# A change to a kernel

A Trainium2 kernel in raw Bass. Each change is traced through the code before it is run; then its result is given, and at the end why.

## The inputs

From the reference program:

~~~python
kernel_name = 'mk_flamingo_gated_d1_seqx_r4_3ae2ac'
~~~

The reference program's inputs, by name, type and shape:

~~~text
x: float32 [8, 512, 256]
ctx_1024: float32 [8, 512, 256]
g_xattn: float32 [1]
g_ffn: float32 [1]
L0_xattn_Wq: float32 [256, 256]
L0_xattn_bq: float32 [256]
L0_xattn_Wk: float32 [256, 256]
L0_xattn_bk: float32 [256]
L0_xattn_Wv: float32 [256, 256]
L0_xattn_bv: float32 [256]
L0_xattn_Wo: float32 [256, 256]
L0_xattn_bo: float32 [256]
L0_ffn_clip_x: float32 [1]
L0_ffn_clip_down: float32 [1]
L0_ffn_w_gate: float32 [704, 256]
L0_ffn_w_up: float32 [704, 256]
L0_ffn_w_down: float32 [256, 704]
~~~

## The kernel

This version passes the check below. Parts that the changes do not touch are left out, as marked.

~~~python
from contextlib import ExitStack
import concourse.bass as bass
from concourse import mybir
F32 = mybir.dt.float32
BF16 = mybir.dt.bfloat16
I16 = mybir.dt.int16
ALU = mybir.AluOpType
ACT = mybir.ActivationFunctionType
AX = mybir.AxisListType
RMAX = bass.bass_isa.ReduceOp.max
P = 128
B, S, D, H = 8, 512, 256, 16
DK = D // H
NC = S // P
DC = D // P
CT = B * P
BANK = 512
I = 704
IC = (I + P - 1) // P
IL = I - (IC - 1) * P
EPS = 1e-5
QMAX = 127.0
# ... lines 23 to 36 left out
def copy_rows(sp, k_stack, q_stack, what, k_copied, q_copied):
    is_q, c, dst, src, n = what
# ... lines 39 to 49 left out
    for _ in range(count):
        nc.tensor.matmul(out, weights, moving, start=True, stop=True)
class Chain:
    def __init__(self, eng, sem):
        self.eng, self.sem, self.n = eng, sem, 0
    def __call__(self, ins):
        self.n += 1
        ins.then_inc(self.sem, 1)
        self.eng.wait_ge(self.sem, self.n)
KRING = 4
PARTS = 3
NT = NC * B
TB = 4
GB = 3
HALF = P // 2
def load_pair(sp, p, k_stack, q_stack, even, odd, both, loaded):
    def rows(stack, h):
        return stack[:, h, 0:HALF, :].rearrange("c p x -> p c x")
    if even is not None:
        sp.dma_start(even[0:HALF], rows(k_stack, 2 * p)).then_inc(loaded, 16)
    if both is not None:
        for j in range(2):
            sp.dma_start(both[j * HALF:(j + 1) * HALF], rows(q_stack, 2 * p + j)).then_inc(loaded, 16)
    if odd is not None:
        sp.dma_start(odd[HALF:P], rows(k_stack, 2 * p + 1)).then_inc(loaded, 16)
def prepare(nc, sem, x, ctx_in, wq, bq, wk, bk, wv, bv, wg, wu, wd, k_stack, q_stack, keep):
    wT, wd_T, w_scale, wd_row = keep["wT"], keep["wd_T"], keep["w_scale"], keep["wd_row"]
    stacked, vpad, xb, cb, drow, drq = (keep[n] for n in ("stacked", "vpad", "xb", "cb", "drow", "drq"))
    x_v = x.rearrange("b (c p) d -> c p b d", p=P)
    c_v = ctx_in.rearrange("b (c p) d -> c p b d", p=P)
    UB, PSLOTS = 3, 4
    with ExitStack() as es:
        def sb(name, shape, dt=F32):
            return es.enter_context(nc.sbuf_tensor(name, shape, dt))
        ident = sb("ident", [P, P])
        ident_b = sb("ident_b", [P, P], BF16)
# ... lines 86 to 95 left out
        wrow = sb("wrow", [P, 2 * IC, D])
        wrq = sb("wrq", [P, 2 * IC, D], BF16)
# ... lines 98 to 110 left out
        psT = es.enter_context(nc.psum_tensor("psT", [P, 2, BANK], F32))
# ... lines 112 to 120 left out
        TR = 2 * DC * 2
# ... lines 122 to 150 left out
        def written_before(u):
            for i in range(GB):
                yield i, 16 * WRITES * len(range(i, u, GB))
        with nc.Block() as block:
            @block.sync
            def _(sp):
# ... lines 157 to 164 left out
                for dst, src in ((bk_s, bk), (bq_s, bq)):
                    for dc in range(DC):
                        sp.dma_start(dst[:, dc:dc + 1], src[dc * P:(dc + 1) * P].rearrange("(h d o) -> d h o", d=DK, o=1),
                                     allow_slow_non_contiguous=True).then_inc(s["b_loaded"], 16)
                sp.dma_start(wv_s[:], wv.rearrange("(c p) n -> p c n", p=P)).then_inc(s["v_w_loaded"], 16)
                sp.dma_start(bv_s[:], bcast_rows(bv, D)).then_inc(s["v_w_loaded"], 16)
                load_ctx(1)
                load_x(1)
# ... lines 173 to 179 stand in the diff
                        sp.wait_ge(s["transposed"], TR * (c + 1))
                        load_ctx(c + 2)
                        load_x(c + 2)
                    for g in range(GROUPS):
                        m, dc = group(c, g)
# ... lines 185 to 194 left out
                        h0 = dc * (H // DC)
                        for r in written:
                            sp.dma_start(stack[c, h0:h0 + H // DC, r * DK:(r + 1) * DK, :].rearrange("h d x -> d h x"),
                                         parts[:, u % GB, plan[r], :]).then_inc(stacked[u % GB], 16)
                for i in range(GB):
                    sp.wait_ge(stacked[i], 16 * WRITES * len(range(i, NC * 2 * DC, GB)))
            @block.gpsimd
            def _(pool):
                pool.memset(ones[:], 1.0).then_inc(s["ones_set"], 1)
                add_identity(pool, ident[:], 1.0, s["id_f"])
                add_identity(pool, ident_b[:], 1.0, s["id_b"])
# ... lines 206 to 220 left out
            def _(pe):
                def turn(k):
                    c, w = k // TR, k % TR
                    if w < TR // 2:
                        src = cb
                        if w == 0:
                            pe.wait_ge(c_loaded[c % 2], 16 * (c // 2 + 1))
                    else:
                        src = xb
                        if w == TR // 2:
                            pe.wait_ge(s["xn_ready"], c + 1)
                    if k >= 2:
                        cc, ww = (k - 2) // TR, (k - 2) % TR
                        if ww < TR // 2:
                            pe.wait_ge(s["c_copied"], cc * TR // 2 + ww + 1)
                        else:
                            pe.wait_ge(s["x_copied"], cc * TR // 2 + ww - TR // 2 + 1)
                    dc, bg = w % (TR // 2) // 2, w % 2
                    for j in range(4):
                        last = nc.tensor.transpose(psT[:, k % 2, j * P:(j + 1) * P],
                                                   src[:, c % 2, bg * 4 + j, dc * P:(dc + 1) * P], ident[:])
                    last.then_inc(s["transposed"], 1)
                def project(c, i):
# ... lines 244 to 253 left out
                    for kc in range(DC):
                        last = nc.tensor.matmul(psP[:, u % PSLOTS, :], w_p[:, kc, dc * P:(dc + 1) * P],
                                                aT[:, kc, n * BANK:(n + 1) * BANK],
                                                start=kc == 0, stop=kc == DC - 1)
                    last.then_inc(s["projected"], 1)
                def project_v(v):
# ... lines 260 to 264 left out
                    for j in range(2):
                        b = 2 * b2 + j
                        for kc in range(DC):
                            last = nc.tensor.matmul(psV[:, v % 2, j * D:(j + 1) * D],
# ... lines 269 to 271 left out
                def turn_weights(t):
                    if t == 0:
                        pe.wait_ge(s["w_quantised"], 5)
                        pe.wait_ge(s["id_b"], 2)
                    if t >= 2:
# ... lines 277 to 291 stand in the diff
                pe.wait_ge(s["id_f"], 2)
                for k in range(TR // 2):
                    turn(k)
                for c in range(NC):
                    for i in range(UN):
                        project(c, i)
                        for k in turns(c, i):
                            turn(k)
# ... lines 300 to 310 left out
                for dc in range(DC):
                    last = nc.tensor.matmul(psT[:, 0, dc * P:(dc + 1) * P], ones[:], diag[:, dc, :], start=True, stop=True)
                last.then_inc(s["wd_row_ready"], 1)
            @block.scalar
            def _(act):
# ... lines 316 to 318 left out
                def copy_ctx(k):
# ... lines 320 to 322 left out
                        act.wait_ge(s["v_projected"], (c - 1) * B // 2)
                    act.wait_ge(s["transposed"], k + 1)
                    nc.scalar.activation(cT[:, c % 2, w // 2, (w % 2) * BANK:(w % 2 + 1) * BANK],
# ... lines 326 to 339 stand in the diff
                    act.wait_ge(s["rest_ready"], u + 1)
                    nc.scalar.activation(parts[:, g % GB, 1, n * BANK:(n + 1) * BANK], rest[:, u % UB, :],
                                         ACT.Copy).then_inc(s["part2_ready"], 1)
                act.wait_ge(s["ones_set"], 1)
                nc.scalar.activation(warm[:], ones[:, 0:B], ACT.Sqrt).then_inc(s["warmed"], 1)
                def permute(w_p, w_s, loaded):
                    act.wait_ge(s[loaded], 16)
                    nc.scalar.activation(w_p[:].rearrange("p c (e d h) -> p (c e) d h", e=DC, d=DK),
                                         w_s[:].rearrange("p c (e h d) -> p (c e) d h", e=DC, d=DK),
                                         ACT.Copy).then_inc(s["w_permuted"], 1)
# ... lines 350 to 354 left out
                for c in range(NC):
                    for i in range(UN):
                        (m, dc), n = group(c, i // 2), i % 2
# ... lines 358 to 361 left out
                        if g >= GB and n == 0:
                            act.wait_ge(stacked[g % GB], 16 * WRITES * (g // GB))
                        nc.scalar.activation(parts[:, g % GB, 0, n * BANK:(n + 1) * BANK], psP[:, u % PSLOTS, :],
                                             ACT.Identity, bias=bias[:, dc:dc + 1]).then_inc(s["part1_ready"], 1)
# ... lines 366 to 381 left out
                nc.scalar.activation(wd_row[:], psT[:, 0, 0:D], ACT.Copy).then_inc(s["w_stored"], 1)
            @block.vector
            def _(dve):
                step = Chain(dve, s["chain"])
# ... lines 386 to 395 left out
                def normalise(c):
# ... lines 397 to 399 left out
                    step(nc.vector.tensor_tensor(tmp[:], rstd[:], rstd[:], ALU.mult))
                    step(nc.vector.tensor_tensor(tmp[:], tmp[:], ve[:], ALU.mult))
                    step(nc.vector.tensor_scalar(tmp[:], tmp[:], -0.5, 1.5, ALU.mult, ALU.add))
                    step(nc.vector.tensor_tensor(rstd[:], rstd[:], tmp[:], ALU.mult))
# ... lines 404 to 407 left out
                def copy_x(k):
# ... lines 409 to 412 left out
                    nc.vector.tensor_copy(xT[:, c % 2, w // 2, (w % 2) * BANK:(w % 2 + 1) * BANK],
                                          psT[:, k % 2, :]).then_inc(s["x_copied"], 1)
                def store_v(v):
# ... lines 416 to 419 left out
                    for j in range(2):
                        last = nc.vector.tensor_tensor(
                            vpad[:, c, 2 * b2 + j, :].rearrange("p (r e d) -> p r e d", e=3, d=DK)[:, :, 0:3:2, :],
                            psV[:, v % 2, j * D:(j + 1) * D].rearrange("p (r e d) -> p r e d", e=2, d=DK),
                            bv_s[:].rearrange("p (r e d) -> p r e d", e=2, d=DK), ALU.add)
# ... lines 425 to 435 stand in the diff
                        last = nc.vector.tensor_reduce(w_max[0:rows, at:at + n], src, AX.X, ALU.max,
                                                       apply_absolute_value=True)
                        yield
                    wstep(last)
                    wstep(nc.vector.tensor_scalar(w_scale[:], w_max[:], 1.0 / QMAX, None, ALU.mult))
                    wstep(nc.vector.reciprocal(w_inv[:], w_scale[:]))
                    for src, _, at, rows, n in regions:
                        for j in range(n):
                            last = nc.vector.tensor_scalar(src[:, j, :], src[:, j, :], w_inv[0:rows, at + j:at + j + 1],
                                                           MAGIC, ALU.mult, ALU.add)
                            if j == 2:
                                yield
                        yield
# ... lines 449 to 455 stand in the diff
                        last = nc.vector.tensor_scalar(diag[:, dc, :], ident[:],
                                                       w_scale[:, 2 * IC + dc:2 * IC + dc + 1], None, ALU.mult)
# ... lines 458 to 462 left out
                for c in range(NC):
                    for i in range(UN):
                        (m, dc), n = group(c, i // 2), i % 2
# ... lines 466 to 468 left out
                        if u >= UB:
                            dve.wait_ge(s["part3_ready"], u - UB + 1)
                        nc.vector.scalar_tensor_tensor(
                            out=rest[:, u % UB, :], in0=psP[:, u % PSLOTS, :], scalar=(bk_s, bq_s)[m][:, dc:dc + 1],
                            in1=parts[:, g % GB, 0, n * BANK:(n + 1) * BANK], op0=ALU.add, op1=ALU.subtract
# ... lines 474 to 489 left out
def maxima(nc, sem, k_stack, q_stack, keep):
# ... lines 491 to 494 left out
    RING = 2
    COPIED = NC - 1
    COUPLES = H // 2
    with ExitStack() as es:
        def head_tile(name):
            return es.enter_context(nc.sbuf_tensor(name, [P, NC, CT], BF16))
# ... lines 501 to 503 left out
        copies = es.enter_context(nc.sbuf_tensor("copies", [P, RING, COPIED, LANES * S], BF16))
        high = es.enter_context(nc.sbuf_tensor("high", [P, NC, LANES * S], BF16))
# ... lines 506 to 509 left out
        with nc.Block() as block:
            @block.sync
            def _(sp):
# ... lines 513 to 530 left out
            def _(pe):
# ... lines 532 to 555 left out
            def _(pool):
                zeros = (k_odd[0], slice(0, HALF)), (k_even[1], slice(HALF, P)), (k_odd[1], slice(0, HALF))
                for n, (tile, rows) in enumerate(zeros):
                    if n:
                        pool.wait_ge(tiles_zeroed, n)
                    pool.memset(tile[rows], 0.0).then_inc(tiles_zeroed, 1)
            @block.scalar
            def _(act):
                for g in range(H * GROUPS):
                    if g > RING:
                        act.wait_ge(updated, g - RING)
                    for kc in range(COPIED):
                        act.wait_ge(scored, g * NC + (kc + 1))
                        dst = copies[:, g % RING, kc, :] if g else high[:, kc, :]
                        nc.scalar.activation(dst, ps[:, kc, :], ACT.Copy).then_inc(copied, 1)
            @block.vector
            def _(dve):
                for g in range(H * GROUPS):
# ... lines 574 to 583 left out
                    nc.vector.tensor_tensor(high[:, 0:COPIED, :], copies[:, g % RING], high[:, 0:COPIED, :], ALU.max
# ... lines 585 to 588 left out
def store_sums(sp, rows_out, out_s, stored, some=range(B)):
    for b in some:
        rows = slice(32 * (b % (B // 2)), 32 * (b % (B // 2) + 1))
        sp.dma_start(rows_out[:, :, b, :].rearrange("a (r p) q -> p (a r) q", p=32),
                     out_s[rows, :].rearrange("p (r b q) -> p r b q", b=2, q=P)[:, :, b // (B // 2), :]).then_inc(stored, 16)
def attend(nc, sem, k_stack, q_stack, out_parts, ffn_small, x_first, keep):
# ... lines 595 to 597 left out
    STEPS = NC * H
    ALL = NC * STEPS
    LAG = 20
    SLAG = 17
    RING = 22
# ... lines 603 to 609 stand in the diff
            return 2 if i % 4 == 3 else 3
        return 7 if i % 4 == 1 else 6
    def preset(n):
# ... lines 613 to 615 left out
    with ExitStack() as es:
        def sb(name, shape, dt=F32):
            return es.enter_context(nc.sbuf_tensor(name, shape, dt))
        e = sb("e", [P, RING // 2, QP, 2, B, 2])
# ... lines 620 to 623 left out
        ps = [es.enter_context(nc.psum_tensor(f"ps_att{i}", [P, BANK], F32)) for i in range(SCORES)]
        recip_v = es.enter_context(nc.psum_tensor("recip_v", [P, BANK], F32))
        acc = es.enter_context(nc.psum_tensor("acc", [P, 4 * BANK], F32))
# ... lines 627 to 630 left out
        def e_at(g, b0, b1):
            slot = g % RING
            return e[:, slot // 2, :, slot % 2, b0:b1, :]
        def by_pairs(vec, n):
            return vec.rearrange("p (q a i) -> p q a i", a=1, i=2).to_broadcast([P, QP, n, 2])
        with nc.Block() as block:
            @block.sync
            def _(sp):
# ... lines 639 to 665 left out
                sp.dma_start(out_s[:, 0:D], bcast_rows(bo, D)).then_inc(bo_loaded, 16)
# ... lines 667 to 680 left out
            def _(pe):
# ... lines 682 to 739 left out
            def _(act):
                def gather(done):
                    act.wait_ge(multiplied, done)
                    nc.scalar.activation(out_s[:], acc[:], ACT.Copy).then_inc(gathered, 1)
                def chunk(qc, first):
                    for i in range(STEPS):
                        if not (first and i < RING):
                            act.wait_ge(multiplied, qc * STEPS + (i - RING + 1))
                        for half in range(2):
                            act.wait_ge(scored, qc * (2 * STEPS) + (2 * i + half + 1))
# ... lines 750 to 755 left out
                            if preset(n + SCORES):
                                act.wait_ge(exped, n + 1)
                                nc.scalar.activation(ps[n % SCORES][:].rearrange("p (b q) -> p b q", q=P),
                                                     shift_at(qc, (i + 1) // H).to_broadcast([P, HB, P]), ACT.Copy,
                                                     scale=-1.0).then_inc(shift_set, 1)
                        if i == LAG - 1 and not first:
                            if qc >= 2:
                                act.wait_ge(stored, 16 * B * (qc - 1))
                            else:
                                act.wait_ge(bo_split, BO_STEPS)
# ... lines 766 to 772 left out
            def _(pool):
                def split_bias():
                    step = Chain(pool, bo_split)
                    left, parts = out_s[:, 0:D], keep["bo_parts"]
                    mid, low = slice(32, 64), slice(64, 96)
                    pool.wait_ge(bo_loaded, 16)
                    step(nc.gpsimd.tensor_copy(parts[:], left[0:96]))
                    nc.gpsimd.tensor_tensor(left[mid], left[mid], parts[mid], ALU.subtract)
                    step(nc.gpsimd.tensor_tensor(left[low], left[low], parts[low], ALU.subtract))
                    nc.gpsimd.tensor_copy(parts[mid], left[mid])
# ... lines 783 to 789 stand in the diff
                        kc = i // H
                        if i % H == 0:
                            pool.wait_ge(recip_ready, qc * NC + (kc + 1))
                        share = pool_share(i, ending)
                        part = e_at(qc * STEPS + i, 0, share)
                        nc.gpsimd.tensor_tensor(part, part, by_pairs(recip[:, kc % 2, :], share), ALU.mult
# ... lines 796 to 800 left out
            def _(dve):
                def scale(g, ending=False):
                    kc = g % STEPS // H
                    share = pool_share(g, ending)
                    part = e_at(g, share, B)
                    nc.vector.tensor_tensor(part, part, by_pairs(recip_v[:, (kc % 2) * P:(kc % 2 + 1) * P], B - share),
                                            ALU.mult).then_inc(dve_scaled, 1)
                SUMS = PAIRS + 1
                def chunk(qc):
                    for i in range(STEPS):
# ... lines 811 to 822 left out
                        nc.vector.tensor_reduce(pair_sums[:, :, h // 2, :],
                                                e[:, g % RING // 2].rearrange("p q s b i -> p q i (s b)"), AX.X, ALU.add
                                                ).then_inc(sum_done, 1)
                        if h == H - 1:
                            dve.wait_ge(sum_done, region * SUMS + PAIRS)
                            nc.vector.tensor_reduce(summed[:].rearrange("p (q i) -> p q i", i=2),
                                                    pair_sums[:].rearrange("p q s i -> p q i s"), AX.X, ALU.add
# ... lines 830 to 843 left out
def ffn(nc, sem, x, out_parts, out, keep):
    wT, wd_T, w_scale, wd_row = keep["wT"], keep["wd_T"], keep["w_scale"], keep["wd_row"]
    wo_s, bo_parts, gates, oT, hs = keep["wo_s"], keep["bo_parts"], keep["gates"], keep["oT"], keep["hs"]
    x_v = x.rearrange("b (c p) d -> c p b d", p=P)
# ... lines 848 to 853 stand in the diff
        ident_f = sb("ident_f4", [P, P])
        minus_exp = sb("minus_exp", [P, 2])
        tanh_g = sb("tanh_g", [P, 2])
        clip = sb("clip", [P, 2])
        x2 = sb("x2", [P, NT, D])
        xn = sb("xn", [P, NT, D])
        xmax = sb("xmax", [P, NB])
# ... lines 861 to 867 stand in the diff
            "exp_ready", "tanh_ready", "ones_set", "y_scaled", "y_ready", "x2_ready", "shift_ready",
            "xn_ready", "var_ready", "root_ready", "xmax_ready", "xmax_all", "rounded", "xn_turned",
            "xqT_ready", "gu_ready", "sil_ready", "u_ready", "h_dve", "h_pool", "hmax_ready", "hmax_turned", "top_ready", "ones_row_set", "id_f", "hmax_all", "h_rounded",
            "hq_ready", "down_ready", "down_used", "sum_ready", "chain1", "chain2")}
# ... lines 872 to 874 left out
        psX = turning.enter_context(nc.psum_tensor("psX", [P, DC, BANK], F32))
        def turn(pe, n, m):
            if n >= NB:
                return
            if n:
                pe.wait_ge(s["rounded"], DC * (n - 1) + m + 1)
            for k in range(TB):
                last = nc.tensor.transpose(psX[:, m, k * P:(k + 1) * P], xn[:, n * TB + k, m * P:(m + 1) * P], ident_f[:])
            last.then_inc(s["xn_turned"], 1)
        with ExitStack() as e1:
            def sb1(name, shape, dt=F32):
                return e1.enter_context(nc.sbuf_tensor(name, shape, dt))
# ... lines 887 to 897 left out
            with nc.Block() as block:
                @block.sync
                def _(sp):
# ... lines 901 to 910 left out
                def _(pool):
# ... lines 912 to 924 left out
                def _(pe):
# ... lines 926 to 950 left out
                def _(act):
# ... lines 952 to 983 left out
                def _(dve):
                    step = Chain(dve, s["chain1"])
# ... lines 986 to 1013 left out
                    for c in range(NC):
# ... lines 1015 to 1019 left out
                        if c == NC - 1:
                            dve.wait_ge(s["exp_ready"], 1)
                            step(nc.vector.tensor_scalar(clip[:], minus_exp[:], 1.0, None, ALU.add))
                            step(nc.vector.reciprocal(clip[:], clip[:]))
                            scale_and_shift(c)
                        if c:
                            step(maximum(2 * c - 2))
                            step(maximum(2 * c - 1))
                    for k in range((NB - 1) * TB, NT):
                        ins = nc.vector.tensor_scalar(xn[:, k, :], x2[:, k, :], mv[:, k, 0:1], rstd[:, k:k + 1],
                                                      ALU.subtract, ALU.mult)
                    step(ins)
                    step(maximum(NB - 1))
                    step(maximum(NB - 2))
                    nc.vector.tensor_reduce(amax[:, 0:1], xmax[:], AX.X, ALU.max).then_inc(s["xmax_ready"], 1)
                    dve.wait_ge(s["xmax_all"], 1)
                    step(nc.vector.tensor_tensor(x_scale[:, 0:1], clip[:, 0:1], amax[:, 1:2], ALU.mult))
                    step(nc.vector.tensor_scalar(x_scale[:, 1:2], x_scale[:, 0:1], 1.0 / QMAX, None, ALU.mult))
# ... lines 1038 to 1045 stand in the diff
            sil = e2.enter_context(nc.sbuf_tensor("sil", [P, SB, BANK], F32))
            up = e2.enter_context(nc.sbuf_tensor("up", [P, 2, BANK], F32))
            ones_row = e2.enter_context(nc.sbuf_tensor("ones_row", [1, P], F32))
            top = e2.enter_context(nc.sbuf_tensor("top", [1, 1], F32))
# ... lines 1050 to 1066 stand in the diff
            with nc.Block() as block:
                @block.scalar
                def _(act):
                    def rounds(n, m):
                        if n >= NB:
                            return
                        if n >= 2 and m == 0:
                            act.wait_ge(s["xqT_ready"], n - 1)
                        act.wait_ge(s["xn_turned"], DC * n + m + 1)
                        nc.scalar.activation(xi[:, n % 2, m], psX[:, m], ACT.Copy, scale=x_scale[:, 2:3]
                                             ).then_inc(s["rounded"], 1)
# ... lines 1078 to 1135 stand in the diff
                    dve.wait_ge(s["hmax_all"], 1)
                    step(nc.vector.tensor_tensor(h_scale[:, 0:1], clip[:, 1:2], spread_max[:, 0:1], ALU.mult))
                    step(nc.vector.tensor_scalar(h_scale[:, 1:2], h_scale[:, 0:1], 1.0 / QMAX, None, ALU.mult))
                    step(nc.vector.reciprocal(h_scale[:, 2:3], h_scale[:, 1:2]))
                    step(nc.vector.tensor_scalar(row[:], wd_row[:], h_scale[:, 1:2], tanh_g[:, 1:2], ALU.mult, ALU.mult))
# ... lines 1141 to 1174 stand in the diff
                    pe.wait_ge(s["ones_row_set"], 1)
                    pe.wait_ge(s["hmax_ready"], 1)
                    nc.tensor.matmul(turned_max[0:1, 0:P], amax[:, 2:3], ident_f[:], start=True, stop=True
                                     ).then_inc(s["hmax_turned"], 1)
                    pe.wait_ge(s["top_ready"], 1)
                    nc.tensor.matmul(spread_max[:, 0:1], ones_row[:], top[:], start=True, stop=True
# ... lines 1181 to 1188 stand in the diff
                def _(act):
# ... lines 1190 to 1203 stand in the diff
                        if half == 0:
                            dve.wait_ge(s["down_ready"], n + 1)
                        t = slice(n * TB + HALF * half, n * TB + HALF * (half + 1))
                        nc.vector.tensor_tensor(
                            xn[:, t, :], psD[:, n % 4, half * BANK:(half + 1) * BANK].rearrange("p (t d) -> p t d", d=D),
                            row[:].rearrange("p (a d) -> p a d", a=1).to_broadcast([P, HALF, D]), ALU.mult
                        ).then_inc(s["down_used"], 1)
                    def summed(n, half):
                        dve.wait_ge(s["down_used"], 2 * n + half + 1)
# ... lines 1213 to 1223 stand in the diff
                            summed(n - 1, 0)
                            summed(n - 1, 1)
                    scaled(NB - 1, 0)
                    summed(NB - 1, 0)
                    scaled(NB - 1, 1)
                    summed(NB - 1, 1)
                @block.tensor
                def _(pe):
                    spin(nc, 6, psD[:, 3, 0:BANK], wd_T[:, 0, 0:P], wd_T[:, 0:2, :])
                    for n in range(NB):
                        pe.wait_ge(s["hq_ready"], n + 1)
# ... lines 1235 to 1244 stand in the diff
                    for n in range(NB):
                        for half in range(2):
                            sp.wait_ge(s["sum_ready"], 2 * n + half + 1)
                            c, b0 = n * TB // B, n * TB % B + 2 * half
                            t = n * TB + 2 * half
                            sp.dma_start(o_v[c, :, b0:b0 + 2, :], xn[:, t:t + 2, :]).then_inc(written, 16)
                    sp.wait_ge(written, 16 * 2 * NB)
def flamingo_block(nc, x, ctx_in, g_x, g_f, wq, bq, wk, bk, wv, bv, wo, bo, clip_x, clip_d, wg, wu, wd, out):
    k_stack = nc.dram_tensor("k_stack", [NC, H, P, CT], BF16, kind="Internal").ap()
    q_stack = nc.dram_tensor("q_stack", [NC, H, P, CT], BF16, kind="Internal").ap()
    out_parts = nc.dram_tensor("out_parts", [NC, D, B, P], F32, kind="Internal").ap()
    with ExitStack() as ctx:
        def sem(name):
            return ctx.enter_context(nc.semaphore(name))
        def sb(name, shape, dt):
            return ctx.enter_context(nc.sbuf_tensor(name, shape, dt))
        V_LEN = (H // 2) * 3 * DK
        sizes = (("qs", H * CT // 2), ("vpad", NC * B * V_LEN), ("ks", KRING * CT // 2), ("out_s", 4 * BANK))
        arena = sb("arena", [P, NT // TB * IC * BANK], F32)
        at, piece = 0, {}
        for name, size in sizes:
            piece[name] = arena[:, at:at + size]
            at += size
        assert at <= NT // TB * IC * BANK
        tokens = piece["qs"].rearrange("p (m i b d) -> p m i b d", m=2, i=2, d=D)
        keep = {
            "wT": sb("wT", [P, 2, DC, IC * P], BF16),
            "wd_T": sb("wd_T", [P, IC, D], BF16),
            "w_scale": sb("w_scale", [P, 2 * IC + DC], F32),
            "wd_row": sb("wd_row", [P, D], F32),
            "wo_s": sb("wo_s", [P, DC, D], F32),
            "bo_parts": sb("bo_parts", [PARTS * 32, D], BF16),
# ... lines 1277 to 1281 left out
            "xb": tokens[:, 0], "cb": tokens[:, 1],
            "drow": piece["out_s"][:, 0:DC * I].rearrange("p (c n) -> p c n", n=I),
            "drq": piece["ks"].bitcast(BF16)[:, 0:DC * I].rearrange("p (c n) -> p c n", n=I),
# ... lines 1285 to 1291 stand in the diff
            "small_loaded": sem("small_loaded"),
            "x_first": piece["ks"].rearrange("p (b d) -> p b d", d=D),
            "x_loaded": [sem(f"x_again{c}") for c in range(NC)],
            "stored": sem("stored"),
        }
        with ExitStack() as att:
            keep["shift"] = att.enter_context(nc.sbuf_tensor("shift", [P, NC, S], BF16))
            keep["minus"] = att.enter_context(nc.sbuf_tensor("minus", [P, P], BF16))
            keep["zero_w"] = att.enter_context(nc.sbuf_tensor("zero_w", [P, P], BF16))
            keep["stacked"] = [sem(f"stacked{i}") for i in range(GB)]
# ... lines 1302 to 1327 left out
~~~

## The check

Each version is built for the chip and then run in the instruction-level simulator with its race detector on. The run must end, and the outputs must be finite and agree with the reference within bounds. A version can fail by a data race, a semaphore race, a deadlock, NaN or inf, wrong values, a read of memory that it has not written, or a refusal by the build. The simulator fills memory that was never written with NaN and refuses most reads of bytes that still belong to an earlier tile.

## Change 1, to the kernel above

~~~diff
--- before.py
+++ after.py
@@ -173,7 +173,9 @@
                 for i, w in enumerate((wg, wu)):
                     sp.dma_start(wrow[:, i * IC:i * IC + IC - 1, :],
                                  w[0:(IC - 1) * P, :].rearrange("(c p) n -> p c n", p=P)).then_inc(s["ffn_w_loaded"], 16)
-                    sp.dma_start(wrow[0:IL, i * IC + IC - 1, :], w[(IC - 1) * P:I, :]).then_inc(s["ffn_w_loaded"], 16)
+                    for half in range(2):
+                        sp.dma_start(wrow[half * IL:(half + 1) * IL, i * IC + IC - 1, :], w[(IC - 1) * P:I, :]
+                                     ).then_inc(s["ffn_w_loaded"], 16)
                 sp.dma_start(drow, wd.rearrange("(c p) n -> p c n", p=P)).then_inc(s["ffn_w_loaded"], 16)
                 for c in range(NC):
                     if c + 2 < NC:
@@ -277,15 +279,17 @@
                         pe.wait_ge(s["w_stored"], t - 1)
                     else:
                         pe.wait_ge(s["x_copied"], NC * TR // 2)
-                    rows = P if t % IC < IC - 1 else IL
                     for dc in range(DC):
+                        turned = psT[:, t % 2, :].bitcast(BF16)[:, dc * P:(dc + 1) * P]
+                        i = (t - 2 * IC) * P
                         if t < 2 * IC:
-                            last = nc.tensor.transpose(psT[:, t % 2, :].bitcast(BF16)[:, dc * P:dc * P + rows],
-                                                       wrq[0:rows, t, dc * P:(dc + 1) * P], ident_b[0:rows, 0:rows])
+                            last = nc.tensor.transpose(turned, wrq[:, t, dc * P:(dc + 1) * P], ident_b[:])
+                        elif i + P <= I:
+                            last = nc.tensor.transpose(turned, drq[:, dc, i:i + P], ident_b[:])
                         else:
-                            i = (t - 2 * IC) * P
-                            last = nc.tensor.transpose(psT[0:rows, t % 2, :].bitcast(BF16)[:, dc * P:(dc + 1) * P],
-                                                       drq[:, dc, i:i + rows], ident_b[:])
+                            for half in range(2):
+                                last = nc.tensor.transpose(turned[half * IL:(half + 1) * IL], drq[:, dc, i:i + IL],
+                                                           ident_b[:])
                     last.then_inc(s["w_turned"], 1)
                 pe.wait_ge(s["ones_set"], 1)
                 spin(nc, 18, psV[:, 0, 0:P], ones[:], ones[:])
@@ -326,14 +330,13 @@
                                          psT[:, k % 2, :], ACT.Copy).then_inc(s["c_copied"], 1)
                 def store_weights(t):
                     act.wait_ge(s["w_turned"], t + 1)
-                    rows = P if t % IC < IC - 1 else IL
                     if t < 2 * IC:
                         nc.scalar.activation(
-                            wT[:, t // IC, :, (t % IC) * P:(t % IC) * P + rows],
-                            psT[:, t % 2, :].bitcast(BF16)[:, 0:2 * P].rearrange("p (c n) -> p c n", n=P)[:, :, 0:rows],
+                            wT[:, t // IC, :, (t % IC) * P:(t % IC + 1) * P],
+                            psT[:, t % 2, :].bitcast(BF16)[:, 0:2 * P].rearrange("p (c n) -> p c n", n=P),
                             ACT.Copy).then_inc(s["w_stored"], 1)
                     else:
-                        nc.scalar.activation(wd_T[0:rows, t - 2 * IC, :], psT[0:rows, t % 2, :].bitcast(BF16)[:, 0:D],
+                        nc.scalar.activation(wd_T[:, t - 2 * IC, :], psT[:, t % 2, :].bitcast(BF16)[:, 0:D],
                                              ACT.Copy).then_inc(s["w_stored"], 1)
                 def second_part(u):
                     g, n = u // 2, u % 2
@@ -425,11 +428,11 @@
                     last.then_inc(s["v_stored"], 1)
                 def weight_steps():
                     wstep = Chain(dve, s["w_chain"])
-                    dve.wait_ge(s["ffn_w_loaded"], 16 * 5)
+                    dve.wait_ge(s["ffn_w_loaded"], 16 * 7)
                     regions = [(wrow[:, i * IC:i * IC + IC - 1, :], wrq[:, i * IC:i * IC + IC - 1, :],
                                 i * IC, P, IC - 1) for i in range(2)]
-                    regions += [(wrow[0:IL, i * IC + IC - 1:(i + 1) * IC, :], wrq[0:IL, i * IC + IC - 1:(i + 1) * IC, :],
-                                 i * IC + IC - 1, IL, 1) for i in range(2)]
+                    regions += [(wrow[:, i * IC + IC - 1:(i + 1) * IC, :], wrq[:, i * IC + IC - 1:(i + 1) * IC, :],
+                                 i * IC + IC - 1, P, 1) for i in range(2)]
                     regions += [(drow[:], drq[:], 2 * IC, P, DC)]
                     wstep(nc.vector.memset(w_max[:], 1.0))
                     for src, _, at, rows, n in regions:
@@ -449,7 +452,7 @@
                     wstep(last)
                     for src, dst, at, rows, n in regions:
                         nc.vector.tensor_scalar(dst, src, MAGIC, None, ALU.subtract).then_inc(s["w_quantised"], 1)
-                        if rows == P:
+                        if n > 1:
                             yield
                     dve.wait_ge(s["id_f"], 2)
                     for dc in range(DC):
@@ -603,7 +606,7 @@
     PAIRS = H // 2
     QP = P // 2
     SCORES = 3
-    BO_STEPS = 6
+    BO_STEPS = 5
     def pool_share(i, ending):
         i %= STEPS
         if ending and i >= STEPS - H:
@@ -783,7 +786,6 @@
                     step(nc.gpsimd.tensor_copy(parts[low], left[low]))
                     step(nc.gpsimd.tensor_tensor(left[low], left[low], parts[low], ALU.subtract))
                     step(nc.gpsimd.tensor_copy(parts[low], left[low]))
-                    step(pool.memset(keep["wT"][:, :, :, I:IC * P], 0.0))
                 split_bias()
                 def chunk(qc, ending):
                     for i in range(STEPS):
@@ -848,6 +850,17 @@
     o_v = out.rearrange("b (c p) d -> c p b d", p=P)
     NB = NT // TB
     PAIRS = B // 2
+    PAIR_ITEMS = 2 * IC - 1
+    ITEMS = NB // 2 * PAIR_ITEMS
+    def first_item(n):
+        return n // 2 * PAIR_ITEMS + (n % 2) * (IC - 1)
+    def items_of(n):
+        return range(first_item(n), first_item(n + 1))
+    def tile_of(k):
+        i = k % PAIR_ITEMS
+        return i if i < IC - 1 else IC - 1 if i == IC - 1 else i - IC
+    def readers_end(n):
+        return n // 2 * PAIR_ITEMS + (PAIR_ITEMS if n % 2 else IC)
     with ExitStack() as es:
         def sb(name, shape, dt=F32):
             return es.enter_context(nc.sbuf_tensor(name, shape, dt))
@@ -861,7 +874,7 @@
         amax = sb("amax", [P, 4])
         x_scale = sb("x_scale", [P, 3])
         h_scale = sb("h_scale", [P, 3])
-        hmax = sb("hmax", [P, NB * IC // 2])
+        hmax = sb("hmax", [P, NB // 2 * PAIR_ITEMS // 2])
         gscale = sb("gscale", [P, 2 * IC])
         row = sb("row", [P, D])
         s = {n: sem("f_" + n) for n in (
@@ -1038,8 +1051,7 @@
                     step(nc.vector.reciprocal(x_scale[:, 2:3], x_scale[:, 1:2]))
                     step(nc.vector.tensor_scalar(gscale[:], w_scale[:, 0:2 * IC], x_scale[:, 1:2], None, ALU.mult))
         GB, UB, SB = 2, 4, 6
-        POOL_J = (1, 3, 5)
-        DVE_J = tuple(j for j in range(IC) if j not in POOL_J)
+        POOL_I = (1, 3, 5, 7, 9)
         with ExitStack() as e2:
             xi = e2.enter_context(nc.sbuf_tensor("xi", [P, 2, DC, BANK], I16))
             xqT = e2.enter_context(nc.sbuf_tensor("xqT", [P, 2, DC, BANK], BF16))
@@ -1050,17 +1062,18 @@
             psG = e2.enter_context(nc.psum_tensor("psG", [P, GB, BANK], F32))
             psU = e2.enter_context(nc.psum_tensor("psU", [P, UB, BANK], F32))
             turned_max, spread_max = (psX[:, i, :] for i in range(2))
+            def by_pool(k):
+                return k % PAIR_ITEMS in POOL_I
             def counts(k):
-                n, j = k // IC, k % IC
-                dve_n = n * len(DVE_J) + sum(d < j for d in DVE_J)
-                return dve_n, k - dve_n
+                pool_n = sum(by_pool(i) for i in range(k))
+                return k - pool_n, pool_n
             def wait_product(eng, k):
-                by_dve, by_pool = counts(k + 1)
-                eng.wait_ge(s["h_dve"], by_dve)
-                if by_pool:
-                    eng.wait_ge(s["h_pool"], by_pool)
+                dve_n, pool_n = counts(k + 1)
+                eng.wait_ge(s["h_dve"], dve_n)
+                if pool_n:
+                    eng.wait_ge(s["h_pool"], pool_n)
             def wait_up(pe, k):
-                if k % IC in POOL_J:
+                if by_pool(k):
                     pe.wait_ge(s["u_ready"], counts(k + 1)[1])
                 else:
                     pe.wait_ge(s["h_dve"], counts(k + 1)[0])
@@ -1078,58 +1091,61 @@
                     rounds(0, 0)
                     rounds(0, 1)
                     for n in range(NB):
-                        for j in range(IC):
-                            k = n * IC + j
+                        for i, k in enumerate(items_of(n)):
+                            j = tile_of(k)
                             act.wait_ge(s["gu_ready"], k + 1)
                             if k >= SB:
                                 wait_product(act, k - SB)
                             nc.scalar.activation(sil[:, k % SB, :], psG[:, k % GB, :], ACT.Silu,
                                                  scale=gscale[:, j:j + 1]).then_inc(s["sil_ready"], 1)
-                            if j in POOL_J:
+                            if by_pool(k):
                                 m = counts(k)[1]
                                 if m >= 2:
                                     act.wait_ge(s["h_pool"], m - 1)
                                 nc.scalar.activation(up[:, m % 2, :], psU[:, k % UB, :], ACT.Copy,
                                                      scale=gscale[:, IC + j:IC + j + 1]).then_inc(s["u_ready"], 1)
-                            if n == 0 and j in (2, 3):
-                                rounds(1, j - 2)
-                            elif n == 0 and j == 5:
-                                rounds(2, 0)
-                            elif n == 1 and j == 0:
-                                rounds(2, 1)
-                            elif n and j in (2, 5):
-                                rounds(n + 2, j // 3)
+                            if n == 0:
+                                if i in (2, 3):
+                                    rounds(1, i - 2)
+                                elif i == 4:
+                                    rounds(2, 0)
+                            elif n == 1:
+                                if i == 0:
+                                    rounds(2, 1)
+                                elif i in (3, 5):
+                                    rounds(3, i // 4)
+                            elif i == 2:
+                                rounds(n + 2, 0)
+                            elif k + 1 == first_item(n + 1):
+                                rounds(n + 2, 1)
                 @block.vector
                 def _(dve):
                     def integers(n):
                         dve.wait_ge(s["rounded"], DC * (n + 1))
                         if n >= 2:
-                            dve.wait_ge(s["gu_ready"], (n - 1) * IC)
+                            dve.wait_ge(s["gu_ready"], readers_end(n - 2))
                         nc.vector.tensor_scalar(xqT[:, n % 2], xi[:, n % 2], -QMAX - 1.0, QMAX, ALU.max, ALU.min
                                                 ).then_inc(s["xqT_ready"], 1)
-                    def part_max(k):
-                        n, part = k // (IC // 2), k % (IC // 2)
-                        wait_product(dve, 2 * k + 1)
-                        return nc.vector.tensor_reduce(hmax[:, k:k + 1], hs[:, n, 2 * part:2 * part + 2], AX.XY, ALU.max,
+                    def part_max(part):
+                        wait_product(dve, 2 * part + 1)
+                        return nc.vector.tensor_reduce(hmax[:, part:part + 1], hs[:, 2 * part:2 * part + 2], AX.XY, ALU.max,
                                                        apply_absolute_value=True)
                     step = Chain(dve, s["chain2"])
                     integers(0)
                     for n in range(NB):
-                        for j in range(IC):
-                            k = n * IC + j
-                            if j in DVE_J:
+                        for i, k in enumerate(items_of(n)):
+                            j = tile_of(k)
+                            if not by_pool(k):
                                 dve.wait_ge(s["sil_ready"], k + 1)
                                 nc.vector.scalar_tensor_tensor(
-                                    out=hs[:, n, j, :], in0=psU[:, k % UB, :],
+                                    out=hs[:, k, :], in0=psU[:, k % UB, :],
                                     scalar=gscale[:, IC + j:IC + j + 1], in1=sil[:, k % SB, :],
                                     op0=ALU.mult, op1=ALU.mult).then_inc(s["h_dve"], 1)
-                            if j == (2 if n else 4) and n + 1 < NB:
+                            if i == (2 if n else 4) and n + 1 < NB:
                                 integers(n + 1)
-                            if j % 2:
-                                k = n * (IC // 2) + j // 2 - 1
-                                if k >= 0:
-                                    part_max(k)
-                    step(part_max(NB * IC // 2 - 1))
+                            if k % 2 and k > 1:
+                                part_max(k // 2 - 1)
+                    step(part_max(ITEMS // 2 - 1))
                     nc.vector.tensor_reduce(amax[:, 2:3], hmax[:], AX.X, ALU.max).then_inc(s["hmax_ready"], 1)
                     dve.wait_ge(s["hmax_turned"], 1)
                     nc.vector.tensor_reduce(top[:], turned_max[0:1, 0:P], AX.X, ALU.max).then_inc(s["top_ready"], 1)
@@ -1141,34 +1157,40 @@
                 @block.gpsimd
                 def _(pool):
                     pool.memset(ones_row[:], 1.0).then_inc(s["ones_row_set"], 1)
-                    for n in range(NB):
-                        for j in POOL_J:
-                            k = n * IC + j
+                    for k in range(ITEMS):
+                        if by_pool(k):
                             m = counts(k)[1]
                             pool.wait_ge(s["u_ready"], m + 1)
-                            nc.gpsimd.tensor_tensor(hs[:, n, j, :], up[:, m % 2, :], sil[:, k % SB, :],
+                            nc.gpsimd.tensor_tensor(hs[:, k, :], up[:, m % 2, :], sil[:, k % SB, :],
                                                     ALU.mult).then_inc(s["h_pool"], 1)
                 @block.tensor
                 def _(pe):
                     spin(nc, 4, psG[:, 1, :], wT[:, 0, 0, 0:P], wT[:, 0, 0, 0:BANK])
                     for n in range(NB):
                         pe.wait_ge(s["xqT_ready"], n + 1)
-                        for j in range(IC):
-                            if n == 0 and j in (1, 2):
-                                turn(pe, 1, j - 1)
-                            elif n == 0 and j in (4, 5):
-                                turn(pe, 2, j - 4)
-                            elif n and j in (1, 4):
-                                turn(pe, n + 2, j // 4)
-                            k = n * IC + j
+                        for i, k in enumerate(items_of(n)):
+                            if n == 0 and i in (1, 2):
+                                turn(pe, 1, i - 1)
+                            elif n == 0 and i == 4:
+                                turn(pe, 2, 0)
+                            elif n == 1 and i == 0:
+                                turn(pe, 2, 1)
+                            elif n == 1 and i in (2, 4):
+                                turn(pe, 3, i // 4)
+                            elif n > 1 and i in (1, 3):
+                                turn(pe, n + 2, i // 3)
+                            j = tile_of(k)
                             if k >= GB:
                                 pe.wait_ge(s["sil_ready"], k - GB + 1)
-                            for i, dst, slot in ((0, psG, k % GB), (1, psU, k % UB)):
-                                if i == 1 and k >= UB:
+                            for w, dst, slot in ((0, psG, k % GB), (1, psU, k % UB)):
+                                if w == 1 and k >= UB:
                                     wait_up(pe, k - UB)
-                                for m in range(DC):
-                                    last = nc.tensor.matmul(dst[:, slot, :], wT[:, i, m, j * P:(j + 1) * P],
-                                                            xqT[:, n % 2, m, :], start=m == 0, stop=m == DC - 1)
+                                for half in range(2 if j == IC - 1 else 1):
+                                    rows = slice(half * IL, (half + 1) * IL) if j == IC - 1 else slice(0, P)
+                                    for m in range(DC):
+                                        last = nc.tensor.matmul(
+                                            dst[rows, slot, :], wT[:, w, m, j * P + rows.start:j * P + rows.stop],
+                                            xqT[:, half if j == IC - 1 else n % 2, m, :], start=m == 0, stop=m == DC - 1)
                             last.then_inc(s["gu_ready"], 1)
                     pe.wait_ge(s["rounded"], DC * NB)
                     spin(nc, 12, psX[:, 1, :], wT[:, 0, 0, 0:P], wT[:, 0, 0, 0:BANK])
@@ -1181,8 +1203,14 @@
                                      ).then_inc(s["hmax_all"], 1)
         turning.close()
         with ExitStack() as e3:
-            hq = e3.enter_context(nc.sbuf_tensor("hq", [P, 2, IC, BANK], BF16))
-            hi = e3.enter_context(nc.sbuf_tensor("hi", [P, 2, IC, BANK], I16))
+            RING = 2 * PAIR_ITEMS
+            hq = e3.enter_context(nc.sbuf_tensor("hq", [P, RING, BANK], BF16))
+            hi = e3.enter_context(nc.sbuf_tensor("hi", [P, PAIR_ITEMS, BANK], I16))
+            def halves(n):
+                a, z = first_item(n), first_item(n + 1)
+                return ((a, a + IC // 2), (a + IC // 2, z))
+            def in_ring(a, z, size):
+                return slice(a % size, a % size + z - a)
             psD = e3.enter_context(nc.psum_tensor("psD", [P, 4, 2 * BANK], F32))
             with nc.Block() as block:
                 @block.scalar
@@ -1190,14 +1218,14 @@
                     for n in range(NB):
                         if n >= 2:
                             act.wait_ge(s["hq_ready"], n - 1)
-                        for j in (0, IC // 2):
-                            nc.scalar.activation(hi[:, n % 2, j:j + IC // 2], hs[:, n, j:j + IC // 2], ACT.Copy,
+                        for a, z in halves(n):
+                            nc.scalar.activation(hi[:, in_ring(a, z, PAIR_ITEMS)], hs[:, a:z], ACT.Copy,
                                                  scale=h_scale[:, 2:3]).then_inc(s["h_rounded"], 1)
                 @block.vector
                 def _(dve):
-                    def clipped(n, j0, j1):
-                        dve.wait_ge(s["h_rounded"], 2 * n + j1 // (IC // 2))
-                        return nc.vector.tensor_scalar(hq[:, n % 2, j0:j1], hi[:, n % 2, j0:j1], -QMAX - 1.0, QMAX,
+                    def clipped(a, z, conversions):
+                        dve.wait_ge(s["h_rounded"], conversions)
+                        return nc.vector.tensor_scalar(hq[:, in_ring(a, z, RING)], hi[:, in_ring(a, z, PAIR_ITEMS)], -QMAX - 1.0, QMAX,
                                                        ALU.max, ALU.min)
                     HALF = TB // 2
                     def scaled(n, half):
@@ -1213,11 +1241,13 @@
                         t = slice(n * TB + HALF * half, n * TB + HALF * (half + 1))
                         nc.vector.tensor_tensor(xn[:, t, :], xn[:, t, :], x2[:, t, :], ALU.add).then_inc(s["sum_ready"], 1)
                     for n in range(NB):
+                        a, z = first_item(n), first_item(n + 1)
                         if n == 0:
-                            clipped(0, 0, IC // 2)
-                        if n >= 2:
-                            dve.wait_ge(s["down_ready"], n - 1)
-                        clipped(n, 0 if n else IC // 2, IC).then_inc(s["hq_ready"], 1)
+                            a = halves(0)[1][0]
+                            clipped(*halves(0)[0], 1)
+                        if n >= 4:
+                            dve.wait_ge(s["down_ready"], n - 3)
+                        clipped(a, z, 2 * n + 2).then_inc(s["hq_ready"], 1)
                         if n:
                             scaled(n - 1, 0)
                             scaled(n - 1, 1)
@@ -1235,10 +1265,14 @@
                         if n >= 4:
                             pe.wait_ge(s["down_used"], 2 * (n - 3))
                         for t in range(TB):
-                            for j in range(IC):
-                                rows = P if j < IC - 1 else IL
-                                last = nc.tensor.matmul(psD[:, n % 4, t * D:(t + 1) * D], hq[0:rows, n % 2, j, t * P:(t + 1) * P],
-                                                        wd_T[0:rows, j, :], start=j == 0, stop=j == IC - 1)
+                            for j in range(IC - 1):
+                                k = (items_of(n)[j] if n % 2 == 0 else items_of(n)[j + 1]) % RING
+                                nc.tensor.matmul(psD[:, n % 4, t * D:(t + 1) * D], hq[:, k, t * P:(t + 1) * P],
+                                                 wd_T[:, j, :], start=j == 0, stop=False)
+                            rows = slice(n % 2 * IL, (n % 2 + 1) * IL)
+                            k = (n // 2 * PAIR_ITEMS + IC - 1) % RING
+                            last = nc.tensor.matmul(psD[:, n % 4, t * D:(t + 1) * D], hq[rows, k, t * P:(t + 1) * P],
+                                                    wd_T[rows, IC - 1, :], start=False, stop=True)
                         last.then_inc(s["down_ready"], 1)
                 @block.sync
                 def _(sp):
@@ -1285,7 +1319,7 @@
             "oT": piece["qs"].rearrange("p (c m x) -> p c m x", c=NC, m=DC),
             "k_first": piece["qs"][:, 0:B * D].bitcast(BF16).rearrange("p (c x) -> p c x", c=NC),
             "q_first": piece["qs"][:, 2 * B * D:3 * B * D].bitcast(BF16).rearrange("p (c x) -> p c x", c=NC),
-            "hs": arena[:].rearrange("p (n j x) -> p n j x", j=IC, x=BANK),
+            "hs": arena[:].rearrange("p (k x) -> p k x", x=BANK),
             "k_loaded": [sem(f"k_loaded{i}") for i in range(KRING)],
             "q_loaded": [sem(f"q_loaded{h}") for h in range(H)],
             "o_loaded": [sem(f"o_loaded{c}") for c in range(NC)],
~~~

### Trace

1. Hunks in order.
- sync: the last chunk of `wrow` is loaded twice, at partitions 0:64 and 64:128. Semaphore: `ffn_w_loaded`.
- PE `turn_weights`: full 128-row transposes. The last chunk of wd goes to both halves of `psT`.
- ACT `store_weights`: stores full widths into `wT` and `wd_T`.
- DVE `weight_steps`: threshold 16*7, 128-row regions, yield test `n > 1`.
- attend: `BO_STEPS` is 5 and the `wT` zeroing is gone.
- ffn: item helpers. `hmax` size, `POOL_I`, `counts`, `wait_product` and `wait_up` change.
- Second ffn block: ACT, DVE, Pool and PE walk 44 items. Turns and rounds move.
- Third block: `hq` becomes a ring of 22 and `hi` a ring of 11. The clips, the waits and the down matmuls change.
- `hs` is viewed as `p k x`.

2. Constants: IC = 6, IL = 704 - 640 = 64, NT = 32, NB = 8, PAIR_ITEMS = 11, ITEMS = 44. `first_item` gives 0, 5, 11, 16, 22, 27, 33, 38, 44. Item 5 of each pair is the shared last chunk, and it lies in the odd n's range. The arena holds 48 items, so `hs` fits.

3. Loads: does 16*7 match? Each of wg and wu has 1 + 2 DMAs, and drow has 1, which makes 7. The wait holds all 128 partitions of `wrow`. The yields used to come for the two 5-chunk regions and for drow. `n > 1` selects the same three (5, 5, 2), and `w_quantised` still reaches 5.

4. Transposes: for t = 17, i = 640 and 768 > 704, so the half loop runs. Input is [128, 64] and output is [64, 128] at partitions 0 and 64. The Trainium skill's TensorE page takes the column tile from the output's start partition, and 64 is allowed. t = 16 has 512 + 128 = 640, so it is full. `wd_T[64:128, 5]` holds the same weights as `wd_T[0:64, 5]`. `wT` columns 704..767 get the duplicate from `wrq` rows 64:128, so the removed memset has no remaining purpose.

5. Bias chain: the steps left in `split_bias` are parts, low subtract, low copy, low subtract, low copy, which is 5. `BO_STEPS = 5` agrees, so the wait in ACT is reachable.

6. Gate/up matmuls: item 5 writes `dst[0:64]` from `xqT[:, 0]` and `dst[64:128]` from `xqT[:, 1]`, each with start at m = 0. Could the second start clear the first group? The halves occupy different quadrants, and the PSUM page limits the clear to the quadrants written, so they stay independent. `integers(2)` overwrites `xqT[:, 0]` after `gu_ready` >= readers_end(0) = 6, which covers item 5. `integers(3)` waits for 11.

7. Does the moved turning schedule deadlock? `turn(2,0)` before item 4 needs `rounded` 3, from `rounds(1,0)` after item 2. `turn(2,1)` before item 5 needs 4, from after item 3. `rounds(2,1)` after item 5 needs `xn_turned` 6, already issued. `integers(2)` after item 7 needs `rounded` 6, met. In the middle, n = 3: `turn(5,1)` before item 19 needs `rounded` 10, from after item 15. At the end, `integers(7)` after item 35 needs 16, supplied after item 32. No cycle appears.

8. Products: Pool items are 1, 3, 5, 7, 9, then 12, 14 and so on. `counts` counts them globally. For slot reuse of `sil`, ACT at k = 6 waits for the products through item 0. `up` waits `h_pool` >= m - 1. `part_max` runs parts 0..20 in the loop and 21 after it, and `hmax` has 22 columns. These agree.

9. Space in the third block is tight, so bytes are added, with small tensors rounded up to 32 (rounding assumed). Kept: 98304 + 6144 + 3072 + 64 + 1024 + 2048 + 512 = 111168. ffn tensors: 512 + 96 + 65536 + 32 + 96 + 96 + 64 + 1024 = 67456. New: `hq` 22528 + `hi` 11264 = 33792. The total is 212416 against about 208 KiB. The keep entries at lines 1277 to 1281 are left out, so this cannot be closed exactly. The printed lines show no overflow.

10. Rings of the third block: `hi` slots are 0:5 for even n and 5:11 for odd n, without wrap. ACT's wait `hq_ready` >= n - 1 covers n - 2. `hq` begins at 0, 5, 11, 16 for n = 0..3, without wrap.

11. Who writes the shared item before PE reads it? For n = 0 the DVE runs `clipped(*halves(0)[0], 1)`, which is items 0:3. It then runs `clipped(3, 5, 2).then_inc(s["hq_ready"], 1)`. Item 5 is not among them. It is written only at n = 1 by `clipped(5, 11, 4)`, which raises `hq_ready` to 2.

12. PE at n = 0 waits `pe.wait_ge(s["hq_ready"], n + 1)`, that is 1. For t = 0 it reads items 0..4, then `k = (n // 2 * PAIR_ITEMS + IC - 1) % RING` = 5 and `hq[rows, k, ...]` with rows 0:64. Does another wait order this read after the n = 1 clip? The only other wait is `down_used` for n >= 4. The `spin` before the loop orders nothing against DVE. So DVE's write of slot 5 and PE's read of slot 5 have no order either way.

13. Does it recur? n = 2 waits for 3 and reads item 16, written by the clip that makes `hq_ready` 4. The same holds for n = 4 (slot 5) and n = 6 (slot 16). Odd n are sound.

14. The reverse direction has a gap as well. The clip at n = 5 rewrites slot 5 after `down_ready` >= 2, which covers both readers of the old item 5. That part closes, so the missing order is only before the even reads.

15. What would the read find? `hq` slot 5 covers bytes 5120 to 6143 of the block's space. If `e3` reuses the addresses that `e2` freed, those bytes lie where `xqT` stood, so they are written and finite. A NaN is therefore less likely than a race report. Values would be wrong too, but the race detector meets the unordered pair first.

16. Weighing: the missing order between `clipped(5, 11, 4)` on VectorE and the n = 0 down matmul on TensorE is certain on every schedule. The tight space sum is only a possible earlier refusal, and a never-written report is a lesser alternative. The forecast is a data race on `hq` slot 5.

Verdict before the run: it fails with a data race (chance of passing: 4 in 100).

### Result

The version read memory that it had not written, or went out of bounds.

~~~text
RuntimeError: Attempt to read data for sbuf tensor hq (id: 80) accessed memory that's potentially conflicting with
  - xqT (line 1057, 
~~~

## Trying a fix

Steps 11 to 13 found it. The message, cut after "xqT (line 1057,", names `hq` as read; line 1057 belongs to `xqT`, which step 15 places under slot 5. Even n must wait for the next clip; TensorE's wait alone supplies that for all four pairs.

~~~diff
--- before.py
+++ after.py
@@ -1262,5 +1262,5 @@
                     spin(nc, 6, psD[:, 3, 0:BANK], wd_T[:, 0, 0:P], wd_T[:, 0:2, :])
                     for n in range(NB):
-                        pe.wait_ge(s["hq_ready"], n + 1)
+                        pe.wait_ge(s["hq_ready"], n + 2 - n % 2)
                         if n >= 4:
                             pe.wait_ge(s["down_used"], 2 * (n - 3))
~~~

Even n now waits for 2, 4, 6 and 8, so the shared item is clipped before TensorE reads either half. No cycle appears: the clip at n + 1 needs at most `down_ready` n, supplied by earlier matmuls, and eight increments exist. Ring reuse stays covered by `down_ready` >= n - 3. The remaining risk is a fault in the two row halves or in left-out lines that this read hid. Chance of passing: 88 in 100.

The patched version passed the check.

The run confirms that the longer wait clears the refused read, and it is a cure; the patched version was not run on a chip. It gives up overlap: even n now starts its five unshared items only after the clip of n + 1. The same wait could stand before the first matmul of the shared item, or the even clip could take that item in. All of change 1 is kept.

## Why change 1 failed

Every element that is read must have its write ordered before the read. Where one semaphore wait is to supply that order, reaching the awaited count must imply that all those writes have finished. Before the change `hq_ready` rose after all IC chunks of that n were clipped, so n + 1 was enough.

A chip could read old bytes too (not run): no semaphore holds the matmul until the clip has finished, and the Trainium skill's overview calls engines parallel and synchronized only through semaphores.

The trace in hindsight. Steps 11 to 13 found the fault itself; steps 15 and 16 misjudged the form in which it would be met. Step 15 placed slot 5 inside the old `xqT`, yet concluded "the race detector meets the unordered pair first", and step 16 called a never-written report "a lesser alternative". The check's own text says the simulator "refuses most reads of bytes that still belong to an earlier tile". Step 14 opens with "The reverse direction has a gap as well", which is false, as its own last sentence shows: `down_ready` covers the ring reuse.

The printed order favours that refusal. After `hq_ready` = 1, PE needs only five matmuls before it reads item 5. VectorE needs `h_rounded` = 4 and then a clip of six items of 512 elements.

Step 9 left the space sum open, and the run got past the build. The recounts of the items, turning waits and ring reuse in steps 2, 7, 10 and 14 hold, and the patched version passed with all of them unchanged.

To carry over. When a shared work item is read by two iterations, check that the semaphore count awaited by the earlier reader covers its write. If that first write is still to come and the buffer reuses freed space, the simulator may refuse the read of an earlier tile's bytes before any race is reported.
